# A change to a kernel

A Trainium2 kernel in Tile for eight cores. Each change is traced through the code before it is run; then its result is given, and at the end why.

## The inputs

From the reference program:

~~~python
kernel_name = 'mk_macaron_d1_jaxref_r8_a7a9cc'
~~~

The reference program's inputs, by name, type and shape, before any split over the cores:

~~~text
L0_attn_x: bfloat16 [8, 512, 128]
L0_attn_w_qkv: bfloat16 [192, 128]
L0_attn_w_proj: bfloat16 [128, 128]
L0_attn_q_gain: bfloat16 [16]
L0_ffn_router_w: bfloat16 [8, 128]
L0_ffn_rg: bfloat16 [8, 128, 512]
L0_ffn_ru: bfloat16 [8, 128, 512]
L0_ffn_rd: bfloat16 [8, 512, 128]
L0_ffn_sg: bfloat16 [128, 1024]
L0_ffn_su: bfloat16 [128, 1024]
L0_ffn_sd: bfloat16 [1024, 128]
~~~

## The kernel

This version passes the check below. Parts that the changes do not touch are left out, as marked.

~~~python
import contextlib
import itertools
import numpy as np
import ml_dtypes
import concourse.bass as bass
from concourse import mybir
AF = mybir.ActivationFunctionType
ALU = mybir.AluOpType
AX = mybir.AxisListType
BF = mybir.dt.bfloat16
F16 = mybir.dt.float16
F32 = mybir.dt.float32
I32 = mybir.dt.int32
EPS = float(np.finfo(np.float32).eps)
GRP = [list(range(8))]
W = 104
CAP = 640.0
OFF = 1000.0
ASC = 1.0 / 64
GMAX = 21.0
def input_shard_spec():
    return {"L0_attn_x": (("core_a", "core_b", "hbm"), None, None)}
def bc(ap, axis, n):
    u = ap.unsqueeze(axis)
    shape = list(u.shape)
    shape[axis] = n
    return u.to_broadcast(shape)
def kernel(tc, ins, outs):
    nc = tc.nc
    V, A, G, T, S = nc.vector, nc.scalar, nc.gpsimd, nc.tensor, nc.sync
# ... lines 31 to 34 left out
    c16 = np.concatenate([np.eye(128), ut, np.ones((128, 128)), np.tile(np.arange(W)[None] - OFF, (128, 1)), ut - 1.0,
                          np.tile(np.arange(128)[None], (128, 1)), tok, np.tile(128.0 * np.arange(6)[None], (128, 1)),
                          np.tile((np.arange(16) > 0)[None], (128, 1))], 1).astype(np.float16)
# ... lines 38 to 41 left out
    tie = np.tile((-1e-30 * np.arange(8))[None], (128, 1))
# ... lines 43 to 45 left out
    c32 = np.concatenate([np.eye(128), cs, tie, selh, np.tile(640.0 * np.arange(8)[None], (128, 1))], 1).astype(np.float32)
# ... lines 47 to 50 left out
    with tc.sbuf_pool(name="w", bufs=1) as wp, tc.sbuf_pool(name="a", bufs=1) as ap, tc.sbuf_pool(name="s", bufs=2) as sp:
      if True:
        x0 = wp.tile([128, 4, 128], BF, name="x0")
        vpid = V.partition_id()
        dum = wp.tile([128, 1], F32, name="dum")
# ... lines 56 to 59 left out
        k16 = wp.tile([128, NC16], F16, name="k16")
        A.dma_start(out=k16[:, 0:384], in_=c16_d[:, 0:384])
        A.dma_start(out=k16[:, 384:NC16], in_=c16_d[:, 384:NC16])
        rw = wp.tile([8, 128], BF, name="rw")
        S.dma_start(out=rw[:], in_=ins["L0_ffn_router_w"][:, :])
        k32 = wp.tile([128, 212], F32, name="k32")
        A.dma_start(out=k32[:], in_=c32_d[:, :])
        tw = wp.tile([64, 5, 128], BF, name="tw")
        S.dma_start(out=tw[:, 0:3, :], in_=ins["L0_attn_w_qkv"].rearrange("(k p) h -> p k h", p=64))
        S.dma_start(out=tw[:, 3:5, :], in_=ins["L0_attn_w_proj"].rearrange("(k p) h -> p k h", p=64))
        sg = wp.tile([128, 1024], BF, name="sg")
        su = wp.tile([128, 1024], BF, name="su")
        sd = wp.tile([128, 8, 128], BF, name="sd")
# ... lines 73 to 75 left out
        gain_b = wp.tile([128, 16], BF, name="gain_b")
        S.dma_start(out=gain_b[:], in_=ins["L0_attn_q_gain"][:].unsqueeze(0).to_broadcast([128, 16]))
        pid = S.partition_id()
        rmask = wp.tile([128, 16], F32, name="rmask")
        S.dma_start(out=rmask[:], in_=tri_d[bass.ds(pid, 1), :].to_broadcast([128, 16]))
        eg = wp.tile([128, 1, 512], BF, name="eg")
        eu = wp.tile([128, 1, 512], BF, name="eu")
        ed = wp.tile([128, 4, 128], BF, name="ed")
# ... lines 84 to 86 left out
        rg = wp.tile([128, 8, 512], BF, name="rg")
        ru = wp.tile([128, 8, 512], BF, name="ru")
        rd = wp.tile([128, 8, 4, 128], BF, name="rd")
        def load_experts():
            for e in range(8):
                S.dma_start(out=rg[:, e], in_=ins["L0_ffn_rg"][e])
                S.dma_start(out=ru[:, e], in_=ins["L0_ffn_ru"][e])
                S.dma_start(out=rd[:, e], in_=ins["L0_ffn_rd"][e].rearrange("(p c) h -> p c h", c=4))
# ... lines 95 to 101 left out
        QX = [ap.tile([128, 4, 128], F16, name="Q%d" % i) for i in range(2)]
        KS = [ap.tile([128, 4, 128], F16, name="K%d" % i) for i in range(2)]
# ... lines 104 to 107 left out
        KT = [[ap.tile([128, 512], F16, name="KT%d%d" % (s, g)) for g in range(4)] for s in range(2)]
        for t in KT[0] + KT[1]:
            G.memset(t[:], 0.0)
        va = ap.tile([128, 4, 4, 9], F16, name="va")
        G.memset(va[:], 1.0)
        rwT = wp.tile([128, 8], F32, name="rwT")
        rwb = wp.tile([128, 8], BF, name="rwb")
        rsum = wp.tile([128, 8], F32, name="rsum")
        idb = wp.tile([128, 128], BF, name="idb")
        V.tensor_copy(idb[:], id16)
        oneb = wp.tile([128, 128], BF, name="oneb")
        V.tensor_copy(oneb[:], one16)
        with tc.psum_pool(name="pp0", bufs=1) as pp0:
            pr = pp0.tile([128, 8], BF, name="pr", tag="m")
# ... lines 122 to 124 left out
            ps = pp0.tile([128, 8], F32, name="ps", tag="m2")
            T.matmul(ps[:], lhsT=oneb[:], rhs=rwb[:], start=True, stop=True)
            V.tensor_copy(rsum[:], ps[:])
        def rsqrt(v, n, iters, nm):
            *_, y = rsqrt_steps(v, n, iters, nm)
            return y
        def rsqrt_steps(v, n, iters, nm):
            y = sp.tile([128, n], F32, name="ry" + nm, tag="ry%d" % n)
            t = sp.tile([128, n], F32, name="rt" + nm, tag="rt%d" % n)
            u = sp.tile([128, n], F32, name="ru" + nm, tag="ru%d" % n)
# ... lines 135 to 147 left out
        epsb = wp.tile([128, 2], F32, name="epsb")
        G.memset(epsb[:, 0:1], EPS)
        G.memset(epsb[:, 1:2], 1e-5)
        def rsqrt_act(out, v, scale, col):
            A.activation(out, v, AF.Ln, scale=scale, bias=epsb[:, col:col + 1])
            A.activation(out, out, AF.Exp, scale=-0.5)
        mhalf = wp.tile([128, 4], F32, name="mhalf")
        G.memset(mhalf[:], -0.5)
        iot8 = wp.tile([128, W, 8], F16, name="iot8")
        G.tensor_copy(iot8[:], bc(iot, 2, 8))
        x1 = ap.tile([128, 4, 128], F32, name="x1")
        x2 = ap.tile([128, 4, 128], F32, name="x2")
        wTs = []
        QT = [ap.tile([128, 512], F16, name="QT%d" % X) for X in range(2)]
        gains = ap.tile([128, 16], F32, name="gains")
        gmi = ap.tile([128, 1], I32, name="gmi")
        def gain_steps():
            gm = ap.tile([128, 1], F32, name="gm")
            V.tensor_scalar(gains[:], gain_b[:], float(1.0 / np.sqrt(np.float32(8))), None, ALU.mult)
            V.tensor_reduce(gm[:], gain_b[:], axis=AX.X, op=ALU.max, apply_absolute_value=True)
            V.tensor_scalar(gm[:], gm[:], GMAX, None, ALU.is_gt)
            V.tensor_copy(gmi[:], gm[:])
        def query_transposes(a, pt):
            if a:
                pqb = pt([128, 2, 256], F16, "pqtb")
                pq = [pqb[:, X, :] for X in range(2)]
            else:
                pq = [pt([128, 256], F16, "pqt%d" % X) for X in range(2)]
            for X in range(2):
                for b in range(2):
                    T.transpose(pq[X][:, 128 * b:128 * b + 128], QX[X][:, 2 * a + b, :], id16)
            for X in range(2):
                (V.tensor_copy if a or X else A.copy)(QT[X][:, 256 * a:256 * a + 256], pq[X][:, 0:256])
        def true_max(a, pt):
            for X in range(2):
                for g in range(4):
                    for s in range(2):
                        for i in (2 * a, 2 * a + 1):
# ... lines 186 to 188 left out
                            fb = sp.tile([128, 512], F32, name="fb", tag="fb")
# ... lines 190 to 193 left out
        def prep(a, x, pt):
            r = slice(2 * a, 2 * a + 2)
            copy = A.copy
            def small(n, shape, dt=F32):
                return ap.tile(shape, dt, name="%s_%d" % (n, a))
            st, mv, rs = small("pst", [128, 2, 6]), small("pmv", [128, 2, 2]), small("prs", [128, 2])
            for b in range(2):
                V.bn_stats(st[:, b, :], x[:, 2 * a + b, :])
            for b in range(2):
                V.bn_aggr(mv[:, b, :], st[:, b, :])
            rsqrt_act(rs[:], mv[:, :, 1], 1.0, 1)
            yield
            h16 = small("ph16", [128, 2, 128], F16)
            if a:
                G.tensor_scalar(h16[:, 0, :], x[:, 2, :], mv[:, 0, 0:1], rs[:, 0:1], ALU.subtract, ALU.mult)
                yield
                V.tensor_scalar(h16[:, 1, :], x[:, 3, :], mv[:, 1, 0:1], rs[:, 1:2], ALU.subtract, ALU.mult)
            else:
                for b in range(2):
                    V.tensor_scalar(h16[:, b, :], x[:, b, :], mv[:, b, 0:1], rs[:, b:b + 1], ALU.subtract, ALU.mult)
            ph = pt([128, 256], F16, "pha")
            for b in range(2):
# ... lines 216 to 258 left out
            def assemble_q():
                for X in range(2):
                    for s in range(2):
                        dst = QX[X][:, r].rearrange("p i (g c) -> p i g c", g=4)[:, :, :, 9 * s:9 * s + 8]
                        rxs = rr[:, :, 0:16].rearrange("p i (g X s) -> p i g X s", X=2, s=2)[:, :, :, X, s]
                        src = t1[:].rearrange("p i (g X s) d -> p i g X s d", X=2, s=2)[:, :, :, X, s, :]
                        V.tensor_tensor(dst, src, bc(rxs, 3, 8), ALU.mult)
# ... lines 266 to 268 left out
            if a:
                pkb = pt([128, 2, 256], F16, "pktb")
                pk = [pkb[:, s, :] for s in range(2)]
            else:
                pk = [pt([128, 256], F16, "pkt%d" % s) for s in range(2)]
            for s in range(2):
# ... lines 275 to 279 left out
            for g in range(4):
                for s in range(2):
                    (V.tensor_copy if a or s else A.copy)(KT[s][g][32 * g:32 * g + 32, 256 * a:256 * a + 256], pk[s][32 * g:32 * g + 32, 0:256])
                if a and g == 1:
                    yield
                    query_transposes(a, pt)
# ... lines 286 to 289 left out
        i128r = wp.tile([128, 128, 8], F16, name="i128r")
        msk = wp.tile([128, 2, 128], BF, name="msk")
        w3 = tw[:].rearrange("p k (g c) -> p (k g) c", c=64)
        tab = ap.tile([64, 10, 64], F32, name="t_ab")
        tsc = ap.tile([64, 10], BF, name="t_sc")
        thp = ap.tile([64, 10], F32, name="t_thp")
        thn = ap.tile([64, 10], F32, name="t_thn")
        q1 = ap.tile([64, 10, 64], BF, name="t_q1")
        q2 = ap.tile([64, 10, 64], BF, name="t_q2")
        def tern_a():
            A.activation(tab[:], w3, AF.Abs)
        tsm = ap.tile([64, 10], F32, name="t_sm")
        def tern_b():
            V.tensor_reduce(tsm[:], tab[:], axis=AX.X, op=ALU.add)
        def tern_b2():
            V.tensor_scalar(tsc[:], tsm[:], 1.0 / 64, None, ALU.mult)
            V.tensor_scalar(tsc[:], tsc[:], float(np.float32(ml_dtypes.bfloat16(1e-8))), None, ALU.max)
            V.tensor_scalar(thp[:], tsc[:], 0.501953125, None, ALU.mult)
            V.tensor_scalar(thn[:], tsc[:], -0.501953125, None, ALU.mult)
        def tern_c(k):
            if k == 0:
                V.tensor_tensor(q1[:], w3, bc(thp[:], 2, 64), ALU.is_gt)
            else:
                V.tensor_tensor(q2[:], w3, bc(thn[:], 2, 64), ALU.is_lt)
        def tern_d():
            G.tensor_tensor(q1[:], q1[:], q2[:], ALU.subtract)
            G.tensor_tensor(q1[:], q1[:], bc(tsc[:], 2, 64), ALU.mult)
            G.tensor_tensor(q1[:], q1[:], w3, ALU.subtract)
            G.tensor_tensor(q1[:], q1[:], w3, ALU.add)
        def tern_e(pm):
            pt = pm.tile([128, 320], BF, name="t_pt", tag="m")
            q1v = q1[:].rearrange("p (k g) c -> p k (g c)", g=2)
            for k in range(5):
                T.transpose(pt[:, 64 * k:64 * k + 64], q1v[:, k, :], idb[0:64, 0:64])
            wT = wp.tile([128, 320], BF, name="wT")
            A.copy(wT[:], pt[:])
            return wT
        hd = nc.dram_tensor("hd", [8, 128, 1024], F16)
        ed_d = nc.dram_tensor("ed_d", [8, 5, 128, 128], F32)
        def gather(out, table, idx):
            G.indirect_dma_start(out=out, out_offset=None, in_=table, in_offset=bass.IndirectOffsetOnAxis(ap=idx, axis=0))
        preps = []
        alloc = {}
        def pt_(shape, dt, n):
            return alloc["pt"](shape, dt, n)
        def ffn_ep(x, y):
            with tc.psum_pool(name="epm", bufs=3) as pm, tc.psum_pool(name="epacc", bufs=1) as pacc, \
                    tc.psum_pool(name="epg", bufs=2) as pg, tc.psum_pool(name="epu", bufs=2) as pu:
                ET = mybir.EngineType
                alloc["pt"] = lambda shape, dt, n: pm.tile(shape, dt, name=n, tag="m")
                with tc.manual_schedule(engines={ET.PE, ET.Activation, ET.DVE, ET.Pool, ET.SP}):
                    ffn_ep_body(x, y, pg, pu, pacc, pm)
                big = nc.values_load(gmi[0:1, 0:1], min_val=0, max_val=1)
                with tc.If(big > 0):
                    true_max(0, pt_)
        def ffn_ep_body(x, y, pg, pu, pacc, pm):
            nm = "E"
            def small(n, shape, dt=F32):
                return sp.tile(shape, dt, name=n + nm, tag=n + nm, bufs=1)
            xT = sp.tile([128, 512], BF, name="xT" + nm, tag="xT", bufs=1)
            pt = pm.tile([128, 512], BF, name="pt" + nm, tag="m")
# ... lines 351 to 354 left out
            pl = pm.tile([128, 4, 8], F32, name="pl" + nm, tag="m")
            for j in range(4):
                T.matmul(pl[:, j, :], lhsT=xT[:, 128 * j:128 * j + 128], rhs=rwb[:], start=True, stop=True)
            st = small("st", [128, 4, 6])
            mv = small("mv", [128, 4, 2])
            for j in range(4):
                V.bn_stats(st[:, j, :], x[:, j, :])
            for j in range(4):
                V.bn_aggr(mv[:, j, :], st[:, j, :])
            vv = small("vv", [128, 8])
            V.tensor_scalar(vv[:, 0:4], mv[:, :, 1], 1e-5, None, ALU.add)
            V.tensor_scalar(vv[:, 4:8], mv[:, :, 1], 1.0 + EPS, EPS * 1e-5, ALU.mult, ALU.add)
            ms = small("ms", [128, 4, 8])
            V.tensor_tensor(ms[:], bc(mv[:, :, 0], 2, 8), bc(rsum[:], 1, 4), ALU.mult)
            steps = rsqrt_steps(vv[:], 8, 3, nm)
            next(steps)
            V.tensor_tensor(ms[:], bc(tieb, 1, 4), ms[:], ALU.subtract)
            next(steps)
            L = small("L", [128, 4, 8])
# ... lines 374 to 378 left out
            eq = small("eq", [128, 4, 8])
            V.tensor_tensor(eq[:], L[:], bc(m1[:], 2, 8), ALU.is_equal)
            next(steps)
            L2 = small("L2", [128, 4, 8])
# ... lines 383 to 392 left out
            with tc.collective(replica_groups=GRP, shared_outs=[mall[:], hd[:, :, :]], sems=2) as cc:
# ... lines 394 to 396 left out
                for j in range(4):
                    V.tensor_scalar(h32[:, j, :], x[:, j, :], mv[:, j, 0:1], rs[:, j:j + 1], ALU.subtract, ALU.mult)
                A.copy(hx[:, :, 0, :], h32[:])
                tern_b()
# ... lines 401 to 406 left out
            for k in range(2):
                ph = pm.tile([128, 512], F16, name="ph%d" % k + nm, tag="m")
                for j in range(4):
                    T.transpose(ph[:, 128 * j:128 * j + 128], hx[:, j, k, :], id16)
                hTk = sp.tile([128, 512], F16, name="hT%d" % k + nm, tag="hT%d" % k, bufs=1)
                A.copy(hTk[:], ph[:])
                hT.append(hTk)
            def gate_up(i, gT, N, wg, wu, cw):
                pgt = pg.tile([128, 512], F32, name="g" + i + nm, tag="g")
                put = pu.tile([128, 512], F32, name="u" + i + nm, tag="u")
                for dst, w in ((pgt, wg), (put, wu)):
                    for c in range(cw):
                        for k in range(2):
                            T.matmul(dst[:, N * c:N * c + N], lhsT=w(c), rhs=gT[k], start=(k == 0), stop=(k == 1))
                return pgt, put
            def product(i, gu, act, eng):
                sl = sp.tile([128, 512], F32, name="sl" + i + nm, tag="sl")
                A.activation(sl[:], gu[0][:], AF.Silu)
                a32 = sp.tile([128, 512], F32, name="a32" + i + nm, tag="a32", bufs=6)
                V.tensor_tensor(a32[:], gu[1][:], sl[:], ALU.mult)
                def split():
                    A.copy(act[0], a32[:])
                    eng.tensor_tensor(act[1], a32[:], act[0], ALU.subtract)
                return split
            sgv, suv = (w[:].rearrange("p (m c) -> p c m", c=8) for w in (sg, su))
            acts = [sp.tile([128, 8, 512], BF, name="acts%d" % k + nm, tag="acts%d" % k, bufs=1) for k in range(2)]
            def shared_gu(c):
                return gate_up("s%d" % c, [h[:] for h in hT], 512, lambda _: sgv[:, c, :], lambda _: suv[:, c, :], 1)
            def shared_prod(c, gu, eng):
                return product("s%d" % c, gu, [acts[k][:, c, :] for k in range(2)], eng)
# ... lines 437 to 444 left out
            pr = pm.tile([128, 16, 2], F32, name="pr" + nm, tag="m")
# ... lines 446 to 449 left out
            gu1 = shared_gu(1)
            rk = small("rk", [128, 32], F16)
            V.tensor_copy(rk[:], pr[:].rearrange("p t b -> p (t b)"))
            ge = small("ge", [128, 32, 6], F16)
            V.tensor_tensor(ge[:], bc(rk[:], 2, 6), bc(thr, 1, 32), ALU.is_ge)
            hs_ = small("hs_", [128, 32], F16)
            with nc.allow_low_precision("small integers"):
                V.tensor_reduce(hs_[:], ge[:, :, 1:6], axis=AX.X, op=ALU.add)
            lo = small("lo", [128, 32], F16)
            V.scalar_tensor_tensor(lo[:], hs_[:], -128.0, rk[:], ALU.mult, ALU.add)
            tern_b2()
            shared_prod(0, gu, G)()
            Bs = [sp.tile([128, 128, 8], F16, name="B%d" % q + nm, tag="B%d" % q, bufs=1) for q in range(4)]
            def onehot(q):
                V.tensor_tensor(Bs[q][:], i128r[:], bc(lo[:, 8 * q:8 * q + 8], 1, 128), ALU.is_equal)
            onehot(0)
            gd = small("gd", [128, 32, 5], F16)
            V.tensor_tensor(gd[:], ge[:, :, 0:5], ge[:, :, 1:6], ALU.subtract)
            AV = small("AV", [128, 32, 2, 5], F16)
            V.tensor_tensor(AV[:], bc(gd[:], 2, 2), bc(mt[:], 3, 5), ALU.mult)
            pi = pm.tile([128, 2, 5], F32, name="pi" + nm, tag="m")
            for q in range(4):
                if q:
                    onehot(q)
                for t in range(8):
                    T.matmul(pi[:].rearrange("p c h -> p (c h)"), lhsT=Bs[q][:, :, t], rhs=AV[:, 8 * q + t].rearrange("p c h -> p (c h)"), start=(q == 0 and t == 0), stop=(q == 3 and t == 7), skip_group_check=True)
            acc = pacc.tile([128, 4, 128], F32, name="acc" + nm, tag="acc")
            def warm(n):
                for _ in range(n):
                    T.matmul(acc[:].rearrange("p j h -> p (j h)"), lhsT=id16, rhs=hT[0][:], start=True, stop=True, skip_group_check=True)
# ... lines 480 to 484 left out
            gx = [sp.tile([128, 256], F16, name="gx%d" % t, tag="gx%d" % t, bufs=1) for t in range(5)]
# ... lines 486 to 501 left out
            def stage_t(t):
                ph = pm.tile([128, 2, 128], F16, name="phg%d" % t + nm, tag="m")
                for k in range(2):
                    T.transpose(ph[:, k, :], gx[t][:, 128 * k:128 * k + 128], id16)
                gTs[t] = sp.tile([128, 2, 128], F16, name="gT%d" % t, tag="gT", bufs=3)
                V.tensor_copy(gTs[t][:], ph[:])
            def stage_g(t):
                gus[t] = gate_up("e%d" % t, [gTs[t][:, k, :] for k in range(2)], 128, lambda c: egv[:, c, :], lambda c: euv[:, c, :], 4)
            def stage_p(t):
                acs[t] = [sp.tile([128, 4, 128], BF, name="ace%d%d" % (k, t), tag="ac%d" % k, bufs=3) for k in range(2)]
                splits[t] = product("e%d" % t, gus[t], [a[:].rearrange("p c t -> p (c t)") for a in acs[t]], V)
            def stage_e(t):
                pe = pm.tile([128, 128], F32, name="pe%d" % t + nm, tag="m")
                for k in range(2):
                    for c in range(4):
                        T.matmul(pe[:], lhsT=acs[t][k][:, c, :], rhs=ed[:, c, :], start=(c == 0 and k == 0), stop=(c == 3 and k == 1))
                A.copy(eo[:, t, :], pe[:])
            def shared_down(c):
                for j in range(4):
                    for k in range(2):
                        T.matmul(acc[:, j, :], lhsT=acts[k][:, c, 128 * j:128 * j + 128], rhs=sd[:, c, :], start=(c == 0 and j == 0 and k == 0), stop=(c == 7 and k == 1), skip_group_check=True)
            with tc.collective(replica_groups=GRP, shared_outs=[ed_d[:, :, :, :]], sems=5) as cc:
                incs = []
                def send(t0, t1):
                    incs.append(cc.remote_dma_broadcast_einops(ed_d[:, t0:t1], eo[:, t0:t1, :], remote_sem=cc.sems[len(incs)], repeat="R p t f -> S R t p f", exact_deps=True))
# ... lines 527 to 534 left out
                pf = pm.tile([128, 4, 8], F32, name="pf" + nm, tag="m")
# ... lines 536 to 589 left out
                gain_steps()
                dd = small("dd", [128, 4])
                V.tensor_tensor(dd[:], m2[:], m1[:], ALU.subtract)
                V.tensor_tensor(dd[:], dd[:], rs[:, 4:8], ALU.mult)
                th = small("th", [128, 4])
                A.activation(th[:], dd[:], AF.Tanh, scale=0.5)
                w12 = small("w12", [128, 4, 2])
                V.tensor_scalar(w12[:, :, 0], th[:], -0.25, 0.25, ALU.mult, ALU.add)
# ... lines 598 to 605 left out
            rb = [sp.tile([128, 128], F32, name="rb%d" % i, tag="rb%d" % i, bufs=1) for i in range(8)]
# ... lines 607 to 616 left out
            A.preload_act_table_set("natural_log_exp_and_others")
            wTs.append(tern_e(pm))
            for c in (6, 7):
                shared_down(c)
            ys = small("ys", [128, 4, 128])
            def routed(a):
                for k, src in ((0, x), (1, ys)):
                    for j in (2 * a, 2 * a + 1):
                        V.scalar_tensor_tensor(ys[:, j, :], rb[2 * j + k][:], w12[:, j, k:k + 1], src[:, j, :], ALU.mult, ALU.add)
            def combine(a):
                r = slice(2 * a, 2 * a + 2)
                V.scalar_tensor_tensor(y[:, r, :], acc[:, r, :], 0.5, ys[:, r, :], ALU.mult, ALU.add)
            places = itertools.cycle([(pm, "m"), (pm, "m"), (pm, "m"), (pu, "u"), (pu, "u")])
            def tail_pt(shape, dt, n):
                pool, tag = next(places)
                return pool.tile(shape, dt, name=n, tag=tag)
            alloc["pt"] = tail_pt
# ... lines 634 to 643 left out
            warm = pg.tile([128, 512], F32, name="warm", tag="g")
            def keep_warm(n):
                for _ in range(n):
                    T.matmul(warm[:], lhsT=id16, rhs=k16[:, 0:512], start=True, stop=True)
# ... lines 648 to 656 left out
        def attn_ffn(x):
            ET = mybir.EngineType
# ... lines 659 to 661 left out
            def small(n, shape, dt=F32):
                return ap.tile(shape, dt, name=n + nm)
            L, eq, mx = small("L", [128, 4, 8]), small("eq", [128, 4, 8]), small("mx", [128, 4, 8])
            m1, m2 = mx[:, :, 0], mx[:, :, 1]
            mk = small("mk", [128, 4, 8], F16)
            mv = small("mv", [128, 4, 2])
            lr = small("lr", [128, 2, 24])
            hs = [small("hs%d" % a, [128, 2, 128], F16) for a in range(2)]
# ... lines 670 to 672 left out
            STt = sp.tile([128, 2, 2, 8, 128], F16, name="STg", tag="acts1", bufs=1)
            ST = [STt[0:W, a] for a in range(2)]
            oh = [[small("oh%d%d" % (a, b), [128, W, 8], F16) for b in range(2)] for a in range(2)]
            ohw = [[sp.tile([128, 8, W], F16, name="ohw%d%d" % (a, b), tag="a32", bufs=6) for b in range(2)] for a in range(2)]
            ev = [small("ev%d" % a, [W, 8, 128], F16) for a in range(2)]
            x3 = [small("x3%d" % a, [128, 256], BF) for a in range(2)]
            evt = sp.tile([128, 2, 8, 256], BF, name="every", tag="acts0", bufs=1)
            every = [evt[:, a] for a in range(2)]
            call = small("call", [128, 8, 8])
            cnt = small("cnt", [128, 8])
            flagi = small("flagi", [128, 1], I32)
            wv = small("wv", [128, 4, 8], F16)
            with tc.psum_pool(name="tacc", bufs=1) as pacc, tc.psum_pool(name="tm", bufs=1) as pm:
                yp = [pacc.tile([128, 2, 16, 9], F32, name="yp%d" % a, tag="acc%d" % a) for a in range(2)]
                counts, rks = {}, {}
                def gather_in(a, f, ohs, tag):
                    pd = (pm if tag in ("m", "n") else pacc).tile([128, 4, W], F32, name="pd", tag=tag)
                    for b in range(2):
                        T.matmul(pd[:], lhsT=hs[a][:, b, :], rhs=ohs[b][:, :, 4 * f:4 * f + 4].rearrange("p c e -> p e c"), start=(b == 0), stop=(b == 1))
                    return pd
                def transp(a, b, ohs, tag):
                    pw = (pm if tag in ("m", "n") else pacc).tile([128, 8, 128], F16, name="pw", tag=tag)
                    for e in range(8):
                        T.transpose(pw[0:W, e, :], ohs[b][:, e, :], id16)
                    return pw
                def chain(a, tags):
                    k = [0]
                    r = slice(2 * a, 2 * a + 2)
                    copy = A.copy if a else V.tensor_copy
                    def pt(shape, dt, n):
                        k[0] += 1
                        tag = tags[k[0] % len(tags)]
                        return (pm if tag in ("m", "n") else pacc).tile(shape, dt, name="%s%d" % (n, a), tag=tag)
                    rc = ap.tile([128, 2, 16], F32, name="rc%d" % a)
                    V.reciprocal(rc[:], yp[a][:, :, :, 8])
                    yn = ap.tile([128, 2, 128], F16, name="yn%d" % a)
# ... lines 709 to 714 left out
                    yT = ap.tile([128, 256], F16, name="yT%d" % a)
                    copy(yT[:], py[:])
                    ysq = ap.tile([128, 256], F16, name="ysq%d" % a)
                    if a:
                        A.activation(ysq[:], py[:], AF.Square)
                    else:
                        V.tensor_tensor(ysq[:], yT[:], yT[:], ALU.mult)
                    yield
# ... lines 723 to 729 left out
                    v2 = ap.tile([128, 2], F32, name="v2%d" % a)
                    V.tensor_scalar(v2[:], pp[:, 256:258], 1.0 / 128, EPS, ALU.mult, ALU.add)
                    ry = ap.tile([128, 2], F32, name="ry%d" % a)
                    G.tensor_tensor(ry[:], v2[:], mhalf[:, 0:2], ALU.pow)
                    yield
                    st = ap.tile([128, 2, 6], F32, name="st%d" % a)
                    xc = ap.tile([128, 2, 128], F32, name="xc%d" % a)
                    vv = ap.tile([128, 2], F32, name="vv%d" % a)
                    rs = ap.tile([128, 2], F32, name="rs%d" % a)
                    nmean = ap.tile([128, 2], F32, name="nmean%d" % a)
                    for b in range(2):
                        j = 2 * a + b
                        V.scalar_tensor_tensor(x2[:, j, :], pp[:, 128 * b:128 * b + 128], ry[:, b:b + 1], x[:, j, :], ALU.mult, ALU.add)
                        if a:
                            V.bn_stats(st[:, b, :], x2[:, j, :])
                            V.bn_aggr(mv[:, j, :], st[:, b, :])
                            V.tensor_scalar(nmean[:, b:b + 1], mv[:, j, 0:1], -1.0, None, ALU.mult)
                    if a == 0:
                        for b in range(2):
                            V.bn_stats(st[:, b, :], x2[:, 2 * a + b, :])
                        yield
                        for b in range(2):
                            V.bn_aggr(mv[:, 2 * a + b, :], st[:, b, :])
                    V.tensor_scalar(vv[:], mv[:, r, 1], 1e-5, None, ALU.add)
                    if a:
                        yield
                    G.tensor_tensor(rs[:], vv[:], mhalf[:, 0:2], ALU.pow)
                    for b in range(2):
                        if a:
                            A.activation(xc[:, b, :], x2[:, 2 * a + b, :], AF.Identity, bias=nmean[:, b:b + 1])
                        else:
                            V.tensor_scalar(xc[:, b, :], x2[:, 2 * a + b, :], mv[:, 2 * a + b, 0:1], None, ALU.subtract)
                        if a and b == 0:
                            yield
                    yield
                    if a == 0:
                        yield
                    px = pt([128, 256], F32, "px")
                    for b in range(2):
                        T.transpose(px[:, 128 * b:128 * b + 128], xc[:, b, :], id32)
                    xcT = ap.tile([128, 256], F32, name="xcT%d" % a)
                    copy(xcT[:], px[:])
                    for b in range(2):
                        if a:
                            A.activation(hs[a][:, b, :], xc[:, b, :], AF.Identity, scale=rs[:, b:b + 1])
                        else:
                            V.tensor_scalar(hs[a][:, b, :], xc[:, b, :], rs[:, b:b + 1], None, ALU.mult)
                    yield
# ... lines 778 to 783 left out
                    V.tensor_tensor(mk[:, r], L[:, r], bc(m2[:, r], 2, 8), ALU.is_ge)
                    V.tensor_tensor(eq[:, r], L[:, r], bc(m1[:, r], 2, 8), ALU.is_equal)
                    if a == 0:
                        yield
# ... lines 788 to 790 left out
                    copy(hT[a], ph[:])
                    yield
                    pk = pt([128, 24], F32, "pk")
                    lrk = pk[:, 0:16].rearrange("p (b e) -> p b e", b=2)
                    for b in range(2):
                        T.matmul(lrk, lhsT=u16, rhs=bc(mk[:, 2 * a + b, :], 1, 2), start=(b == 0), stop=False, skip_group_check=True)
                    T.matmul(lrk[:, 1, :], lhsT=id16, rhs=mk[:, 2 * a, :], start=False, stop=True, skip_group_check=True)
                    for b in range(2):
                        T.matmul(pk[:, 16:24], lhsT=one16, rhs=mk[:, 2 * a + b, :], start=(b == 0), stop=(b == 1), skip_group_check=True)
                    rk = rks[a] = ap.tile([128, 2, 8], F16, name="rk%d" % a)
                    V.scalar_tensor_tensor(rk[:], mk[:, r], -OFF, lrk, ALU.mult, ALU.add)
                    if a:
                        for b in range(2):
                            V.tensor_tensor(oh[a][b][:], iot8[:], bc(rk[:, b, :], 1, W), ALU.is_equal)
                    V.tensor_copy(lr[:, a, :], pk[:])
                    if a:
                        V.tensor_tensor(cnt[:], lr[:, 0, 16:24], lr[:, 1, 16:24], ALU.add)
                        counts["cm"] = tc.collective(replica_groups=GRP, shared_outs=[call[:]], sems=1)
                        cc = counts["cc"] = counts["cm"].__enter__()
                        cc.remote_dma_broadcast_einops(call[:], cnt[:], remote_sem=cc.sems[0], repeat="R p f -> S p R f")
                        flag = small("flag", [128, 1])
                        V.tensor_reduce(flag[:], lr[:, :, 16:24], axis=AX.XY, op=ALU.max)
                        V.tensor_copy(flagi[:], flag[:])
                    yield
                    for b in range(2):
                        if a == 0:
                            V.tensor_tensor(oh[a][b][:], iot8[:], bc(rk[:, b, :], 1, W), ALU.is_equal)
                            yield
                    for f in range(2):
                        pd = gather_in(a, f, oh[a], tags[f % len(tags)])
                        (V.tensor_copy if f else copy)(hg[a][:, 4 * f:4 * f + 4, :], pd[:])
                        yield
                def units_of(a):
                    for gp in range(2):
                        kt = 2 * a + 1
                        yield a, gp, [(X, s, kt, 128 * kt, 128, True) for X in range(2) for s in range(2)]
                        for kt in range(2 * a, -1, -1):
                            for X in range(2):
                                yield a, gp, [(X, s, kt, 256 * a, 256, kt == 2 * a) for s in range(2)]
                started = [False, False]
                def scores(psc, a, gp, pieces):
                    sc = psc.tile([128, 2, 512], F32, name="sc", tag="gu")
                    for gi in range(2):
                        g, o = 2 * gp + gi, 0
                        for X, s, kt, q0, N, diag in pieces:
                            T.matmul(sc[:, gi, o:o + N], lhsT=KT[s][g][:, 128 * kt:128 * kt + 128], rhs=QT[X][:, q0:q0 + N], start=True, stop=True)
                            o += N
                    return sc
                def expo(sc, a, gp, pieces):
                    P = sp.tile([128, 2, 512], BF, name="P", tag="P", bufs=5)
                    A.activation(P[:], sc[:], AF.Exp)
                    return P
                def masks(P, a, gp, pieces):
                    o = 0
                    for i, (X, s, kt, q0, N, diag) in enumerate(pieces):
                        blk = P[:, :, o:o + 128]
                        if diag and i % 2:
                            G.affine_select(blk, blk, [[0, 2], [1, 128]], ALU.is_ge, 0.0, base=0, channel_multiplier=-1)
                        elif diag:
                            V.tensor_tensor(blk, blk, msk[:], ALU.mult)
                        o += N
                def values(P, a, gp, pieces):
                    for gi in range(2):
                        g, o = 2 * gp + gi, 0
                        for X, s, kt, q0, N, diag in pieces:
                            for c in range(N // 128):
                                b = (q0 // 128 + c) % 2
                                T.matmul(yp[a][:, b, 4 * g + 2 * X + s, :], lhsT=P[:, gi, o:o + 128], rhs=va[:, kt, g, :], start=not started[a], stop=(kt == 0), skip_group_check=True)
                                started[a] = True
                                o += 128
                sgv, suv = (w[:].rearrange("p (m c) -> p c m", c=8) for w in (sg, su))
                def hidden(pg, pu, rhs, N, wg, wu, between, pool, after, tag="actg"):
                    pgt = pg.tile([128, 512], F32, name="g" + nm, tag="g")
                    put = pu.tile([128, 512], F32, name="u" + nm, tag="u")
# ... lines 865 to 868 left out
                    sl = sp.tile([128, 512], F16, name="sl" + nm, tag="slg", bufs=3)
                    A.activation(sl[:, 0:n], pgt[:, 0:n], AF.Silu)
                    if not after:
                        between()
                    act = sp.tile([128, 512], F16, name="act" + nm, tag=tag, bufs=6 if tag == "actg" else 2)
                    if pool:
                        ups = sp.tile([128, 512], F16, name="ups" + nm, tag="upsg", bufs=3)
                        A.activation(ups[:, 0:n], put[:, 0:n], AF.Copy, scale=ASC)
                        G.tensor_tensor(act[:, 0:n], ups[:, 0:n], sl[:, 0:n], ALU.mult)
                    else:
                        V.scalar_tensor_tensor(act[:, 0:n], put[:, 0:n], ASC, sl[:, 0:n], ALU.mult, ALU.mult)
                    if after:
                        between()
                    return act
                def expert_hidden(pg, pu, e, rhs, between, pool, after, tag="actg"):
                    rgv, ruv = (w[:, e].rearrange("p (m c) -> p c m", c=4) for w in (rg, ru))
                    return hidden(pg, pu, rhs, W, [rgv[:, c, :] for c in range(4)], [ruv[:, c, :] for c in range(4)], between, pool, after, tag)
                def expert_down(pe, e, act):
                    for c in range(4):
                        T.matmul(pe[0:W, e % 4, :], lhsT=act[:, W * c:W * c + W], rhs=rd[:, e, c, :], start=(c == 0), stop=(c == 3), skip_group_check=True)
                acc = [None, None]
                def first(a):
                    if acc[a] is None:
                        acc[a] = pacc.tile([128, 2, 128], F32, name="acc%d" % a + nm, tag="acc%d" % a)
                        return True
                    return False
                pes = {}
                def up(pg, pu, a, u, between, pool, after):
                    if u < 4:
                        return hidden(pg, pu, hT[a], 256, [sgv[:, 2 * u + i, :] for i in range(2)], [suv[:, 2 * u + i, :] for i in range(2)], between, pool, after)
                    return expert_hidden(pg, pu, u - 4, hg[a][:, u - 4, :], between, pool, after)
                def down(a, u, act):
                    if u < 4:
                        for i in range(2):
                            for b in range(2):
                                st_ = first(a)
                                T.matmul(acc[a][:, b, :], lhsT=act[:, 256 * i + 128 * b:256 * i + 128 * b + 128], rhs=sd[:, 2 * u + i, :], start=st_, stop=False, skip_group_check=True)
                        return
                    e = u - 4
                    if e % 4 == 0:
                        pes[a] = pm.tile([128, 4, 128], F32, name="pe%d" % a, tag="n")
                    expert_down(pes[a], e, act)
                    if e % 4 == 3:
                        A.copy(ev[a][:, e - 3:e + 1, :], pes[a][0:W])
                def scatter(a, es=range(8), bs=range(2)):
                    for e in es:
                        for b in bs:
                            st_ = first(a)
                            T.matmul(acc[a][:, b, :], lhsT=ST[a][:, b, e, :], rhs=ev[a][:, e, :], start=st_, stop=(e == 7), skip_group_check=True)
                def finish_half(a):
                    V.scalar_tensor_tensor(x3[a][:].rearrange("p (b h) -> p b h", b=2), acc[a][:], 0.5 / ASC, x2[:, 2 * a:2 * a + 2, :], ALU.mult, ALU.add)
                    send(a)
                def weights():
                    vv2 = small("vv2", [128, 4])
                    V.tensor_scalar(vv2[:], mv[:, :, 1], 1.0 + EPS, EPS * 1e-5, ALU.mult, ALU.add)
                    rs2 = small("rs2", [128, 4])
                    G.tensor_tensor(rs2[:], vv2[:], mhalf[:], ALU.pow)
                    dd = small("dd", [128, 4])
                    V.tensor_tensor(dd[:], m2, m1, ALU.subtract)
                    yield
                    V.tensor_tensor(dd[:], dd[:], rs2[:], ALU.mult)
                    counts["cc"].wait_inc(counts["cc"].sems[0], 16, acquire=[call[:]])
                    counts["cm"].__exit__(None, None, None)
                    cm = small("cm", [128, 8, 8])
                    V.tensor_tensor(cm[:], call[:].rearrange("p r e -> p e r"), bc(rmask[:, 0:8], 1, 8), ALU.mult)
                    base = small("base", [128, 2, 8])
                    V.tensor_reduce(base[:, 0, :], cm[:], axis=AX.X, op=ALU.add)
                    V.tensor_tensor(base[:, 1, :], base[:, 0, :], lr[:, 0, 16:24], ALU.add)
                    fullc = small("fullc", [128, 2, 2, 8])
                    V.tensor_tensor(fullc[:], lr[:, :, 0:16].rearrange("p a (b e) -> p a b e", b=2), bc(base[:], 2, 2), ALU.add)
                    wa, wb = small("wa", [128, 4, 8]), small("wb", [128, 4, 8])
                    fv = fullc[:].rearrange("p a b e -> p (a b) e")
                    V.scalar_tensor_tensor(wb[:], fv, CAP, mk[:], ALU.is_lt, ALU.mult)
                    V.scalar_tensor_tensor(wa[:], fv, CAP, eq[:], ALU.is_lt, ALU.mult)
                    V.tensor_scalar(wb[:], wb[:], 0.5, None, ALU.mult)
                    V.tensor_tensor(wa[:], wb[:], wa[:], ALU.subtract)
                    yield
                    th = small("th", [128, 4])
                    A.activation(th[:], dd[:], AF.Tanh, scale=0.5)
                    V.tensor_tensor(wa[:], wa[:], bc(th[:], 2, 8), ALU.mult)
                    V.tensor_tensor(wv[:], wa[:], wb[:], ALU.add)
                    yield
                    yield
                    for a in range(2):
                        for b in range(2):
                            (G if a else V).tensor_tensor(ohw[a][b][:], oh[a][b][:].rearrange("p c e -> p e c"), bc(wv[:, 2 * a + b, :], 2, W), ALU.mult)
                    yield
                    yield
                    for a in range(2):
                        for b in range(2):
                            pw = transp(a, b, ohw[a], ("m", "acc1")[b])
                            V.tensor_copy(ST[a][:, b], pw[0:W])
                            yield
                        if a == 0:
                            scatter(0)
                            finish_half(0)
                            yield
                    scatter(1, range(4))
                def send(a):
                    with tc.collective(replica_groups=GRP, shared_outs=[every[a]], sems=1) as cc:
                        (recv,) = cc.sems
                        cc.remote_dma_broadcast_einops(every[a], x3[a][:], remote_sem=recv, repeat="R p f -> S p R f")
                        cc.wait_inc(recv, 16, acquire=[every[a]])
                    S.dma_start(out=out_d.rearrange("r (a p b) h -> a p r (b h)", a=2, b=2)[a], in_=every[a])
                def step(g):
                    return next(g, "end") is None
                def overflow(pg, pu):
                    acc2 = pacc.tile([128, 512], F32, name="acc2", tag="acc1")
                    wo = sp.tile([128, 4, 8], F16, name="wo", tag="wo")
                    for a in range(2):
                        r = slice(2 * a, 2 * a + 2)
                        V.scalar_tensor_tensor(wo[:, r], rks[a][:], W - OFF, wv[:, r], ALU.is_ge, ALU.mult)
                    pw = pm.tile([8, 4, 128], F16, name="pwo", tag="m")
                    for j in range(4):
                        T.transpose(pw[:, j, :], wo[:, j, :], id16)
                    wt = sp.tile([8, 512], F16, name="wto", tag="wto")
                    V.tensor_copy(wt[:], pw[:].rearrange("p j c -> p (j c)"))
                    for e in range(8):
                        pb = pm.tile([128, 512], F32, name="pbo", tag="m")
                        T.matmul(pb[:], lhsT=id16[0:8, e:e + 1].to_broadcast([8, 128]), rhs=wt[:], start=True, stop=True)
                        rgv, ruv = (w[:, e].rearrange("p (m c) -> p c m", c=4) for w in (rg, ru))
                        for c in range(4):
                            act = hidden(pg, pu, hTa[:], 512, [rgv[:, c, :]], [ruv[:, c, :]], lambda: None, False, False, "act2")
                            V.tensor_tensor(act[:], act[:], pb[:], ALU.mult)
                            T.matmul(acc2[:], lhsT=rd[:, e, c, :], rhs=act[:], start=(e + c == 0), stop=(e + c == 10), skip_group_check=True)
                    o32 = sp.tile([128, 512], F32, name="o32", tag="fb")
                    V.tensor_scalar(o32[:], acc2[:], 0.5 / ASC, None, ALU.mult)
                    po = pm.tile([128, 512], F32, name="po", tag="m")
                    for j in range(4):
                        T.transpose(po[:, 128 * j:128 * j + 128], o32[:, 128 * j:128 * j + 128], id32)
                    V.tensor_tensor(x2[:], x2[:], po[:].rearrange("p (j h) -> p j h", j=4), ALU.add)
                c0, c1 = chain(0, ("m", "n")), chain(1, ("m", "acc1"))
                turn = itertools.cycle("mn")
                alloc["pt"] = lambda shape, dt, n: pm.tile(shape, dt, name=n, tag=next(turn))
                with contextlib.ExitStack() as region:
                    region.enter_context(tc.manual_schedule(engines=man))
                    with tc.psum_pool(name="psc", bufs=2) as psc:
# ... lines 1006 to 1009 left out
                        for n, u in enumerate(units):
                            P = expo(sc, *u)
# ... lines 1012 to 1027 left out
                            if len(late) > 2:
                                values(*late.pop(0))
                            if n == 7:
                                step(c0)
                    A.preload_act_table_set("silu_and_others")
                    with tc.psum_pool(name="tpg", bufs=2) as pg, tc.psum_pool(name="tpu", bufs=2) as pu:
                        queue = []
                        wg = weights()
                        def between(n):
                            if n == 5:
                                step(c0)
                            if n != 3:
                                step(c1)
                            if n >= 9 and n != 10:
                                step(wg)
                        order = [(0, u) for u in range(12)] + [(1, u) for u in range(4, 12)] + [(1, u) for u in range(4)]
                        for v in late:
                            values(*v)
                        step(c1)
                        for n, (a, u) in enumerate(order):
                            act = up(pg, pu, a, u, lambda: between(n), n in (2, 3, 7, 8, 9, 11, 12, 20), n >= 12)
                            queue.append((a, u, act))
                            if n == 13:
                                region.close()
                                fl = nc.values_load(flagi[0:1, 0:1], min_val=0, max_val=256)
                                with tc.If(fl > W):
                                    overflow(pg, pu)
                                region.enter_context(tc.manual_schedule(engines=man))
                            if len(queue) > 3:
                                down(*queue.pop(0))
                        scatter(1, range(4, 8))
                        for q in queue:
                            down(*q)
                        finish_half(1)
# ... lines 1062 to 1064 left out
~~~

## The check

Each version is built for the chip and then run in the instruction-level simulator with its race detector on. The run must end, and the outputs must be finite and agree with the reference within bounds. A version can fail by a data race, a semaphore race, a deadlock, NaN or inf, wrong values, a read of memory that it has not written, or a refusal by the build. The simulator fills memory that was never written with NaN and refuses most reads of bytes that still belong to an earlier tile. Tile gives a tile its slot at its first write; tiles of one tag take their slots in the order in which the code first writes them, while other ready work may be reordered; a deadlock over slots is found when the kernel is built.

## Change 1, to the kernel above

~~~diff
--- before.py
+++ after.py
@@ -682,6 +682,7 @@
             cnt = small("cnt", [128, 8])
             flagi = small("flagi", [128, 1], I32)
             wv = small("wv", [128, 4, 8], F16)
+            vv2, rs2 = small("vv2", [128, 4]), small("rs2", [128, 4])
             with tc.psum_pool(name="tacc", bufs=1) as pacc, tc.psum_pool(name="tm", bufs=1) as pm:
                 yp = [pacc.tile([128, 2, 16, 9], F32, name="yp%d" % a, tag="acc%d" % a) for a in range(2)]
                 counts, rks = {}, {}
@@ -752,8 +753,11 @@
                             V.bn_aggr(mv[:, 2 * a + b, :], st[:, b, :])
                     V.tensor_scalar(vv[:], mv[:, r, 1], 1e-5, None, ALU.add)
                     if a:
+                        V.tensor_scalar(vv2[:], mv[:, :, 1], 1.0 + EPS, EPS * 1e-5, ALU.mult, ALU.add)
                         yield
                     G.tensor_tensor(rs[:], vv[:], mhalf[:, 0:2], ALU.pow)
+                    if a:
+                        G.tensor_tensor(rs2[:], vv2[:], mhalf[:], ALU.pow)
                     for b in range(2):
                         if a:
                             A.activation(xc[:, b, :], x2[:, 2 * a + b, :], AF.Identity, bias=nmean[:, b:b + 1])
@@ -799,9 +803,6 @@
                         T.matmul(pk[:, 16:24], lhsT=one16, rhs=mk[:, 2 * a + b, :], start=(b == 0), stop=(b == 1), skip_group_check=True)
                     rk = rks[a] = ap.tile([128, 2, 8], F16, name="rk%d" % a)
                     V.scalar_tensor_tensor(rk[:], mk[:, r], -OFF, lrk, ALU.mult, ALU.add)
-                    if a:
-                        for b in range(2):
-                            V.tensor_tensor(oh[a][b][:], iot8[:], bc(rk[:, b, :], 1, W), ALU.is_equal)
                     V.tensor_copy(lr[:, a, :], pk[:])
                     if a:
                         V.tensor_tensor(cnt[:], lr[:, 0, 16:24], lr[:, 1, 16:24], ALU.add)
@@ -811,6 +812,8 @@
                         flag = small("flag", [128, 1])
                         V.tensor_reduce(flag[:], lr[:, :, 16:24], axis=AX.XY, op=ALU.max)
                         V.tensor_copy(flagi[:], flag[:])
+                        for b in range(2):
+                            V.tensor_tensor(oh[a][b][:], iot8[:], bc(rk[:, b, :], 1, W), ALU.is_equal)
                     yield
                     for b in range(2):
                         if a == 0:
@@ -906,7 +909,8 @@
                         return
                     e = u - 4
                     if e % 4 == 0:
-                        pes[a] = pm.tile([128, 4, 128], F32, name="pe%d" % a, tag="n")
+                        pool, tag = (pacc, "acc1") if a == 0 and e == 4 else (pm, "n")
+                        pes[a] = pool.tile([128, 4, 128], F32, name="pe%d" % a, tag=tag)
                     expert_down(pes[a], e, act)
                     if e % 4 == 3:
                         A.copy(ev[a][:, e - 3:e + 1, :], pes[a][0:W])
@@ -919,14 +923,10 @@
                     V.scalar_tensor_tensor(x3[a][:].rearrange("p (b h) -> p b h", b=2), acc[a][:], 0.5 / ASC, x2[:, 2 * a:2 * a + 2, :], ALU.mult, ALU.add)
                     send(a)
                 def weights():
-                    vv2 = small("vv2", [128, 4])
-                    V.tensor_scalar(vv2[:], mv[:, :, 1], 1.0 + EPS, EPS * 1e-5, ALU.mult, ALU.add)
-                    rs2 = small("rs2", [128, 4])
-                    G.tensor_tensor(rs2[:], vv2[:], mhalf[:], ALU.pow)
                     dd = small("dd", [128, 4])
                     V.tensor_tensor(dd[:], m2, m1, ALU.subtract)
-                    yield
                     V.tensor_tensor(dd[:], dd[:], rs2[:], ALU.mult)
+                    yield
                     counts["cc"].wait_inc(counts["cc"].sems[0], 16, acquire=[call[:]])
                     counts["cm"].__exit__(None, None, None)
                     cm = small("cm", [128, 8, 8])
@@ -973,7 +973,7 @@
                 def step(g):
                     return next(g, "end") is None
                 def overflow(pg, pu):
-                    acc2 = pacc.tile([128, 512], F32, name="acc2", tag="acc1")
+                    acc2 = pm.tile([128, 512], F32, name="acc2", tag="n")
                     wo = sp.tile([128, 4, 8], F16, name="wo", tag="wo")
                     for a in range(2):
                         r = slice(2 * a, 2 * a + 2)
@@ -1036,18 +1036,18 @@
                         def between(n):
                             if n == 5:
                                 step(c0)
-                            if n != 3:
+                            if n not in (3, 9):
                                 step(c1)
-                            if n >= 9 and n != 10:
+                            if n >= 8 and n != 9:
                                 step(wg)
                         order = [(0, u) for u in range(12)] + [(1, u) for u in range(4, 12)] + [(1, u) for u in range(4)]
                         for v in late:
                             values(*v)
                         step(c1)
                         for n, (a, u) in enumerate(order):
-                            act = up(pg, pu, a, u, lambda: between(n), n in (2, 3, 7, 8, 9, 11, 12, 20), n >= 12)
+                            act = up(pg, pu, a, u, lambda: between(n), n in (2, 3, 7, 8, 9, 11, 20), n >= 12)
                             queue.append((a, u, act))
-                            if n == 13:
+                            if n == 12:
                                 region.close()
                                 fl = nc.values_load(flagi[0:1, 0:1], min_val=0, max_val=256)
                                 with tc.If(fl > W):
~~~

### Trace

1. The hunks, in order.
 - `vv2, rs2` become outer `small` tiles, [128,4] F32, in pool `ap`.
 - In `chain(1)`, `vv2` is written before its yield on Vector, and `rs2` after it on Pool.
 - The `oh[1]` one-hots move behind the count broadcast and `flagi`, in the same segment.
 - `pes[0]` at e=4 moves from tag `n` to tag `acc1`.
 - `weights()` loses the `vv2`/`rs2` code and its first yield moves past the `rs2` multiply.
 - `acc2` moves from `acc1` to `n`.
 - `between` skips `c1` at n=9 as well as 3. `wg` now steps at n=8, 10, 11, and so on.
 - n=12 leaves the pool list, and the overflow branch runs at n==12.

2. Names and operands of `vv2`/`rs2`. `chain` assigns `v2`, `vv`, `rs`, but in its printed lines neither `vv2` nor `rs2`, so closure lookup finds the outer tiles. The old `small("vv2")` calls are gone, so no name is doubled. The ops are unchanged: Vector `tensor_scalar` on SBUF, and Pool `pow` with `mhalf[:]`, also [128,4] in SBUF. Pool touches no PSUM here. Growth is nil.

3. Does `vv2` read `mv[:, :, 1]` before all four rows exist? Rows 2 and 3 are written just above by `V.bn_aggr(mv[:, j, :], ...)` for a=1. Rows 0 and 1 come from `c0`, after one of its yields. At n=0, `up` passes `hT[0]`, which `copy(hT[a], ph[:])` writes later in `c0` than its `bn_aggr`. The `vv2` segment of `c1` is at least its third. The printed steps of `c1` start with the one after `for v in late`, so the third falls at n=1 or later. Rows 0 and 1 are emitted before that, and Tile adds the semaphores.

4. Step count of `c1`. Steps now fall at: pre-loop 1; n=0,1,2 give 2,3,4; n=4..8 give 5..9; n=10 gives 10; n=11 gives 11; n=12 gives 12. Visible yields for a=1 put `rs2` in segment 4, `mx`/`mk` in segment 7, the `pk` and count segment in 8, gather f=0 in 9 and f=1 in 10. The omitted lines of `chain` may hold h further yields, which would shift each by up to h. That number is not printed.

5. When must these arrive? `up` at n=12 reads `hg[1][:, 0, :]` before its `between(12)`. So f=0 must be done by step 11: 9+h ≤ 11. `weights` segment 2 uses `counts["cc"]` at n=10, after the `c1` step of the same n: 8+h ≤ 10. `weights` segment 1 at n=8 reads `m1`, `m2` and `rs2`: at most 7+h ≤ 9 and 4+h ≤ 9. All hold for h up to 2.

6. Tag `acc1`, bufs=1. `down` pops item n-3 at n, so `down(0,8)`, which opens the new `pes[0]`, comes at n=11 after `up(11)`. e=5,6,7 follow at n=12,13,14, and `A.copy(ev[a][:, e - 3:e + 1, :], ...)` ends the tile at n=14. Does `c1` write another `acc1` tile within that time? Its f=1 gather uses `tags[1]`, which is `acc1`, at segment 10+h. With h=0 that is n=10; with h=1 it is n=11, inside `up(11)`, so ahead of `down(0,8)`. With h=2 it would be n=12, where its write waits for a tile whose last accessors come later in the code: a possible deadlock. So the trace rests on h ≤ 1.

7. What do the printed lines say about h? With h=1, `pk` and the one-hots sit at n=8, n=9 is skipped, the gathers sit at n=10 and 11, and the `wg` wait at n=10 follows the broadcast by two units. With h=0 the same limits hold with one step to spare for f=0. The omitted blocks before and after `copy(hT[a], ph[:])`/`mk` are short and must hold the logits, max and transposes. Nothing printed requires h=2, so the deadlock stays an unproved possibility.

8. Later `acc1` users. `wg` segments run at n=8,10,11,12,13,14,15,16 as 1 to 8. `transp(0,1)` with `acc1` is segment 8 at n=16, after the n=14 `ev` copy. `transp(1,1)` is segment 11 at n=19. `scatter(1, range(4))` is segment 12 at n=20; it opens `acc[1]` through `first(1)` and reads `ev[1][0:4]`, copied at n=18. `down(1,0)` comes at n=23. None overlaps another.

9. Tag `n` with `acc2`. The e=0 `pes[0]` runs n=7 to 10 and ends with its copy at n=10. `acc2` exists only at n=12. `pes[1]` opens at n=15. `c0` needs `n` for its f=1 gather, whose result `hg[0][:, 4]` is read at n=8; between(5) is its last printed step, ahead of n=7. Inside `overflow`, `pwo`, `pbo` and `po` use `m`, whose last `c1` user is f=0, by n=11.

10. Inputs of the branch at n=12. `flagi` is written with `pk`, by step 10 at the latest for h ≤ 2. `wv` is written in `wg` segment 3 at n=11. `rks[0]` and `rks[1]` exist. The collective closes at n=10, ahead of the `If`. `x2` is updated before `finish_half(0)` at n=17.

11. Scatter half 0: segment 9 at n=17 reads all of `ev[0]`, complete at n=14, and `ST[0]`, written at n=15 and 16. `ohw` is built at n=13 from `oh` and `wv`; four tiles of tag `a32` fit its six slots.

12. Does the count wait at n=10 loop back on itself? Every core issues its broadcast before that wait, and the moved one-hots come after the send and do not gate it. The semaphore value 16 is untouched. Moving `oh[1]` leaves it before the yield that precedes `gather_in`, so its reader still follows its writer.

13. PSUM bits in `acc1`: `expert_down` starts each e with `start=(c == 0)`. The Trainium skill's PSUM page states that such a start clears bits of the bank and not data, so finished columns of earlier e survive. Tags `acc1` and `n` are each one bank of [128,512] F32.

14. At n=12 the activation product moves to Vector: `scalar_tensor_tensor` with `put` as its only PSUM tensor and `sl` in SBUF, which is legal under the one-PSUM-input rule.

15. Weighing: the riskiest new access is `pes[0]` in `acc1` from n=11 to 14. It is closed by `if n not in (3, 9)` placing f=1 at n=10 or 11 for h ≤ 1, and by the `ev` copy before `transp` at n=16. More than one hidden yield might give a deadlock. No printed line yields a fault, so a pass is expected.

Verdict before the run: it passes the check (chance of passing: 83 in 100).

### Result

The version passed the check.

## Why change 1 passed

A near version deadlocked:

~~~text
concourse.bass_interp.DeadlockException: Deadlock detected!
Tile acc2_2445 (needed by I-2444, BassTileConditionalBlock from kernel.py::1053) is waiting for a slot of tag 'acc1' of pool 'tacc' (bufs=1); all of that tag's slots are held by pe0_2410.
If the tiles on a line above must be live at the same time, raise bufs= for their tag or give some of them another tag.
Core 0, ins I-2808, InstMatmult from kernel.py::870 deadlocked waiting for instruction I-2784, InstMatmult from kernel.py::870 to start in instruction I-2808
Core 0, ins I-2809, InstMatmult from kernel.py::870 deadlocked waiting for instruction I-2808, InstMatmult from kernel.py::870 to start in instruction I-2809
[cut]
~~~

From that version to this one:

~~~diff
--- before.py
+++ after.py
@@ -974,5 +974,5 @@
                     return next(g, "end") is None
                 def overflow(pg, pu):
-                    acc2 = pacc.tile([128, 512], F32, name="acc2", tag="acc1")
+                    acc2 = pm.tile([128, 512], F32, name="acc2", tag="n")
                     wo = sp.tile([128, 4, 8], F16, name="wo", tag="wo")
                     for a in range(2):
~~~

The easiest place to break was `acc2` in the overflow branch. `down` opens the second `pes[0]` (e=4) in `acc1` at n=11, because it pops item n-3. That tile is released only after `A.copy(ev[a][:, e - 3:e + 1, :], ...)` at n=14. The branch is now written at `if n == 12`, between the two.

`acc2 = pm.tile([128, 512], F32, name="acc2", tag="n")` keeps this right. Tag `n` was last held by the first `pes[0]`, opened at n=7 and copied out at n=10. `pes[1]` takes it at n=15. So the branch finds the slot free.

The near version differs only in that line. There `acc2` asked for `acc1`, and the message says that the slots of `acc1` (bufs=1) "are held by pe0_2410". The rest of `pe0`'s users come after the branch in code order, and the manual schedule keeps the last of them behind matmuls of `up` (kernel.py::870) that wait for the branch's, so neither could go on. The rule that decides the case comes from the message and the code: a tag with bufs=1 cannot serve a tile needed while the earlier tile's remaining users are still to come and cannot be reordered ahead of it.

In the kernel before the change, `acc2` stood in `acc1` safely because every `pes` tile used tag `n`.

No run on a chip is shown.

The trace in hindsight. Step 9 decided it: it put `acc2` at n=12 in tag `n`, between the copy at n=10 and `pes[1]` at n=15. The recounted pops, `c1` steps and `wg` segments agree.

Step 15 is false in "closed by `if n not in (3, 9)` placing f=1 at n=10 or 11": skipping 9 delays that gather by one unit. Without the skip it would fall at n=9 or 10. What closes the overlap is that at most one further yield lies in the omitted part of `chain`. Step 7 miscounts in "one step to spare for f=0": with h=0 that gather is step 9 and step 5's limit is step 11, so two steps are to spare.

Steps 3, 4, 5, 6 and 7 rested on those left-out lines. The pass shows that the deadlock feared in step 6 did not come.

To carry over. When a change moves an accumulator into a bufs=1 PSUM tag and also moves a conditional block, list each tile of that tag from first write to last read, the tiles inside the branch included, and check that a branch which takes a tile of that tag does not fall between another tile's first write and last read.
